# A change to a kernel

A Trainium2 kernel in raw Bass. Each change is traced through the code before it is run; then its result is given, and at the end why.

## The inputs

From the reference program:

~~~python
kernel_name = 'mk_adj_resnorm_d2_adj_r2_d81ae5'
_drawn_inputs = setup_inputs
def setup_inputs(seed: int=0):
    np.random.seed(seed)
    _w = jnp.asarray
    def _rec_inputs():
        import jax
        import jax.numpy as jnp
        _gk = jax.random.key(seed)
        x = -0.000125 + 0.9999 * jax.random.normal(jax.random.fold_in(_gk, 1), (128, 64, 512), jnp.float32)
        _w = (1.0 + jnp.arange(64, dtype=jnp.float32)) ** (-0.5)
        _w = _w / _w.mean()
        _pij = jnp.clip(0.125 * _w[:, None] * _w[None, :], 0.0, 1.0)
        _a = jax.random.uniform(jax.random.fold_in(_gk, 2), (64, 64)) < _pij
        adj = _a.astype(jnp.int32)
        return (x, adj)
    x, adj = _rec_inputs()
    def _L0_gnn_setup():
        import jax, jax.numpy as jnp
        import numpy as np
        B, N, E, H = (64, 256, 512, 16)
        DH = E // H
        key = jax.random.key(seed)
        ks = jax.random.split(key, 5)
        x = jax.random.normal(ks[0], (B, N, E), dtype=jnp.float32)
        Wqkv = jax.random.normal(ks[1], (E, 3 * E), dtype=jnp.float32) * 0.02
        bqkv = jnp.zeros((3 * E,), dtype=jnp.float32)
        Wproj = jax.random.normal(ks[2], (E, E), dtype=jnp.float32) * 0.02
        bproj = jnp.zeros((E,), dtype=jnp.float32)
        adj = jax.random.randint(ks[3], (N, N), 0, 2, dtype=jnp.int32)
        return {'x': x, 'Wqkv': Wqkv, 'bqkv': bqkv, 'Wproj': Wproj, 'bproj': bproj, 'adj': adj}
    _L0_gnn_all = _L0_gnn_setup()
    _L0_gnn_in = {k: v for k, v in _L0_gnn_all.items() if k in ('Wqkv', 'bqkv', 'Wproj', 'bproj')}
    del _L0_gnn_all
    def _L1_gnn_setup():
        import jax, jax.numpy as jnp
        import numpy as np
        B, N, E, H = (64, 256, 512, 16)
        DH = E // H
        key = jax.random.key(seed)
        ks = jax.random.split(key, 5)
        x = jax.random.normal(ks[0], (B, N, E), dtype=jnp.float32)
        Wqkv = jax.random.normal(ks[1], (E, 3 * E), dtype=jnp.float32) * 0.02
        bqkv = jnp.zeros((3 * E,), dtype=jnp.float32)
        Wproj = jax.random.normal(ks[2], (E, E), dtype=jnp.float32) * 0.02
        bproj = jnp.zeros((E,), dtype=jnp.float32)
        adj = jax.random.randint(ks[3], (N, N), 0, 2, dtype=jnp.int32)
        return {'x': x, 'Wqkv': Wqkv, 'bqkv': bqkv, 'Wproj': Wproj, 'bproj': bproj, 'adj': adj}
    _L1_gnn_all = _L1_gnn_setup()
    _L1_gnn_in = {k: v for k, v in _L1_gnn_all.items() if k in ('Wqkv', 'bqkv', 'Wproj', 'bproj')}
    del _L1_gnn_all
    return {'x': x, 'adj': adj, 'L0_gnn_Wqkv': _L0_gnn_in['Wqkv'], 'L0_gnn_bqkv': _L0_gnn_in['bqkv'], 'L0_gnn_Wproj': _L0_gnn_in['Wproj'], 'L0_gnn_bproj': _L0_gnn_in['bproj'], 'L1_gnn_Wqkv': _L1_gnn_in['Wqkv'], 'L1_gnn_bqkv': _L1_gnn_in['bqkv'], 'L1_gnn_Wproj': _L1_gnn_in['Wproj'], 'L1_gnn_bproj': _L1_gnn_in['bproj']}
def setup_inputs(seed=0):
    import zlib
    import numpy as np
    out = dict(_drawn_inputs(seed))
    spreads = {'L0_gnn_bqkv': (0.0, 0.1),
     'L0_gnn_bproj': (0.0, 0.1),
     'L1_gnn_bqkv': (0.0, 0.1),
     'L1_gnn_bproj': (0.0, 0.1)}
    factors = {}
    for name, (base, spread) in spreads.items():
        noise = np.random.default_rng([zlib.crc32(name.encode()), seed]).standard_normal(out[name].shape)
        drawn = base * np.exp(spread * noise) if base else spread * noise
        out[name] = jnp.asarray(drawn.astype(out[name].dtype))
    for name, factor in factors.items():
        out[name] = (out[name] * factor).astype(out[name].dtype)
    return out
~~~

## The kernel

This version passes the check below. Lines that stand in the diff are not repeated here, as marked.

~~~python
import numpy as np
import concourse.bass as bass
from concourse import mybir
from contextlib import ExitStack
FP32 = mybir.dt.float32
FP32R = mybir.dt.float32r
INT32 = mybir.dt.int32
ALU = mybir.AluOpType
ACT = mybir.ActivationFunctionType
AX = mybir.AxisListType
GRAPHS, NODES, E, H = 128, 64, 512, 16
DH = E // H
P = 128
LAYERS = 2
Q = 32
PAIRS = GRAPHS * NODES // P
GROUP = 4
TOK = GROUP * P
KT = E // P
HG = P // DH
HALVES = NODES // Q
SLOTS = LAYERS * PAIRS
AHEAD = 2 * GROUP
LOAD = AHEAD + 2
X_RING = 4
UNROLL = 2 * GROUP
LOOPS = PAIRS // UNROLL - 1
TILES = 2 * KT
QKA = [1, 3, 5, 7]
QKB = [2, 4, 6, TILES]
SCALE = float(DH) ** -0.5
EPS = 1e-5
MASKED = 3.0e38
LOADED = 16
def gnn_kernel(nc, x, adj, ident, eye, weights, out):
    ctx = ExitStack()
    with ctx:
        def sb(name, shape, dt=FP32):
            return ctx.enter_context(nc.sbuf_tensor(name, shape, dt))
        def pb(name, shape):
            return ctx.enter_context(nc.psum_tensor(name, shape, FP32))
        def sem(name):
            return ctx.enter_context(nc.semaphore(name))
        hidden = nc.dram_tensor("hidden", [PAIRS * P, E], FP32, kind="Internal").ap()
        sources = [x, hidden]
        targets = [hidden, out]
        w_stage = sb("w_stage", [P, KT, 2 * E])
        wqk_h = sb("wqk_h", [P, KT, 2 * E], FP32R)
        wqk_l = sb("wqk_l", [P, KT, 2 * E], FP32R)
        wv_h = sb("wv_h", [P, KT, E], FP32R)
        wv_l = sb("wv_l", [P, KT, E], FP32R)
        wp_h = sb("wp_h", [P, KT, E], FP32R)
        wp_l = sb("wp_l", [P, KT, E], FP32R)
        b_qk = sb("b_qk", [P, LAYERS, TILES])
        b_v = sb("b_v", [P, LAYERS, E])
        b_p = sb("b_p", [P, LAYERS, E])
        idn = sb("idn", [P, P])
        adj_i = sb("adj_i", [P, NODES], INT32)
        eye_s = sb("eye_s", [P, NODES])
        mask = sb("mask", [P, NODES])
        minus_half = sb("minus_half", [P, 1])
        x_in = [sb(f"x_in{b}", [P, E]) for b in range(4)]
        xt_h = [sb(f"xt_h{b}", [P, KT, TOK], FP32R) for b in range(2)]
        xt_l = [sb(f"xt_l{b}", [P, KT, TOK], FP32R) for b in range(2)]
        q_t = [sb(f"q_t{b}", [P, KT, TOK]) for b in range(2)]
        k_t = [sb(f"k_t{b}", [P, KT, TOK]) for b in range(2)]
        k_x = sb("k_x", [P, KT, HG, P])
        v_s = [sb(f"v_s{b}", [P, E]) for b in range(2)]
        t_s = sb("t_s", [P, H * NODES])
        e_s = sb("e_s", [P, H * NODES])
        p_t = sb("p_t", [P, H, 2, NODES])
        y_h = sb("y_h", [P, E], FP32R)
        y_l = sb("y_l", [P, E], FP32R)
        x_res = [sb(f"x_res{b}", [P, E]) for b in range(2)]
        z_out = [sb(f"z_out{b}", [P, E]) for b in range(2)]
        red = sb("red", [P, H * HALVES])
        red_x = sb("red_x", [P, H * HALVES])
        row_max = sb("row_max", [P, H * HALVES])
        row_sum = sb("row_sum", [P, H * HALVES])
        row_inv = sb("row_inv", [P, H * HALVES])
        stats = sb("stats", [P, 6])
        mean_var = sb("mean_var", [P, 2])
        var_eps = sb("var_eps", [P, 1])
        minus_mean = sb("minus_mean", [P, 1])
        rstd = sb("rstd", [P, 1])
        ps_s = pb("ps_s", [P, H * NODES])
        ps_qk = [pb(f"ps_qk{b}", [P, TOK]) for b in range(2)]
        ps_v = pb("ps_v", [P, E])
        ps_t = pb("ps_t", [P, KT * P])
        ps_y = pb("ps_y", [P, E])
        ps_z = pb("ps_z", [P, E])
        first_banks = [ps_t, ps_y, ps_z, ps_v]
# ... lines 93 to 110 stand in the diff
        s_done = sem("s_done")
        pv_done = sem("pv_done")
        proj_done = sem("proj_done")
        qk_kept = sem("qk_kept")
        xh_kept = sem("xh_kept")
        xt_kept = sem("xt_kept")
        kx_built = sem("kx_built")
        v_kept = sem("v_kept")
        masked = sem("masked")
        dve_step = sem("dve_step")
        shifted = sem("shifted")
        exp_done = sem("exp_done")
        inv_ready = sem("inv_ready")
        normed = sem("normed")
        pt_ready = sem("pt_ready")
        yh_kept = sem("yh_kept")
        yl_kept = sem("yl_kept")
        xb_ready = sem("xb_ready")
        z_ready = sem("z_ready")
        var_ready = sem("var_ready")
        pool_step = sem("pool_step")
        out_ready = sem("out_ready")
# ... lines 133 to 139 stand in the diff
                self.p = k % GROUP
                self.last = not isinstance(j, int) or layer * PAIRS + UNROLL * j + k
                self.fixed = isinstance(j, int)
            def count(self, plus=0, each=1):
                return self.j * (UNROLL * each) + each * (self.layer * PAIRS + self.k + plus)
            def ring(self, plus, size, more=0):
                c = (self.layer * PAIRS + self.k + plus) // size + 1 + more
                return self.j * (UNROLL // size * LOADED) + LOADED * c
            def tiles(self, t):
                g = (self.layer * PAIRS + self.k) // GROUP + 1
                return self.j * (UNROLL // GROUP * TILES) + TILES * g + t + 1
            def tile_pair(self, t):
                return GROUP * (1 + t // TILES) - self.p
            def has(self, plus):
                return not self.fixed or self.count(plus) < SLOTS
            def pair(self, plus):
                m = self.layer * PAIRS + self.k + plus
                if self.fixed:
                    m += UNROLL * self.j
                    return m // PAIRS, (m % PAIRS) * P
                return self.layer, self.j * (UNROLL * P) + (self.k + plus) * P
        def run_slots(eng, slot, between=None, loops=LOOPS):
            for layer in range(LAYERS):
                with eng.Fori(0, loops) as j:
                    for k in range(UNROLL):
                        slot(Slot(layer, j, k))
                for j in range(loops, PAIRS // UNROLL):
                    for k in range(UNROLL):
                        slot(Slot(layer, j, k))
# ... lines 169 to 187 stand in the diff
                sp.dma_start(w_stage[:, :, 0:E], w[:, :, 2 * E:3 * E]).then_inc(w_rest_in, LOADED)
                sp.dma_start(w_stage[:, :, E:2 * E], wp).then_inc(w_rest_in, LOADED)
            sp.sem_inc(stored[0], LOADED)
# ... lines 191 to 222 stand in the diff
                    layer, row = s.pair(LOAD)
# ... lines 224 to 230 stand in the diff
                    layer, row = s.pair(1)
                    if layer > 0:
                        sp.wait_ge(stored[(s.k + 1) % 2], s.ring(1 - PAIRS, 2, 1))
                        sp.sem_inc(passed, 1)
                    sp.dma_start(x_res[(s.k + 1) % 2][:], sources[layer][bass.ds(row, P), :]
                                 ).then_inc(res_loaded[(s.k + 1) % 2], LOADED)
                sp.wait_ge(out_ready, s.count(1) + Z_CREDIT)
                sp.sem_inc(passed, 1)
                layer, row = s.pair(0)
                sp.dma_start(targets[layer][bass.ds(row, P), :], z_out[s.k % 2][:]
                             ).then_inc(stored[s.k % 2], LOADED)
                if s.fixed and s.j == LOOPS and s.layer + 1 < LAYERS and s.k == GROUP:
                    wait_qk_split(sp, s.layer + 1)
                    load_w_rest(s.layer + 1)
            run_slots(sp, slot, loops=LOOPS - 1)
            for b in range(2):
                sp.wait_ge(stored[b], LOADED * (SLOTS // 2 + 1))
        @block.tensor
        def _(pe):
            def dense(ps, lhs_h, lhs_l, rhs_h, rhs_l):
                for t in range(KT):
                    nc.tensor.matmul(ps, lhs_l(t), rhs_h(t), start=(t == 0), stop=False)
                    nc.tensor.matmul(ps, lhs_h(t), rhs_l(t), start=False, stop=False)
                    last = nc.tensor.matmul(ps, lhs_h(t), rhs_h(t), start=False, stop=(t == KT - 1))
                return last
            def transpose_x(b, ps=ps_t):
                for t in range(KT):
                    last = nc.tensor.transpose(ps[:, t * P:(t + 1) * P], x_in[b][:, t * P:(t + 1) * P], idn[:])
                last.then_inc(t_done, 1)
            def qk_tile(t, par, count):
                par, t = (par + t // TILES) % 2, t % TILES
                c0 = E + t * P if t < KT else (t - KT) * P
                if isinstance(count, int) and count <= 2:
                    pass
                else:
                    pe.wait_ge(qk_kept, count - 2)
                dense(ps_qk[t % 2][:],
                      lambda r: wqk_h[:, r, c0:c0 + P], lambda r: wqk_l[:, r, c0:c0 + P],
                      lambda r: xt_h[par][:, r, :], lambda r: xt_l[par][:, r, :]).then_inc(qk_done, 1)
            def scores(par, p):
                for g in range(KT):
                    for nh in range(HALVES):
                        for qd in range(4):
                            b, mh = qd // 2, qd % 2
                            n0 = p * P + b * NODES + nh * Q
                            m0 = b * NODES + mh * Q
                            dst = ps_s[Q * qd:Q * qd + Q, :].rearrange("p (h c) -> p h c", h=H)
                            last = nc.tensor.matmul(
                                dst[:, HG * g:HG * g + HG, nh * Q:nh * Q + Q],
                                q_t[par][:, g, n0:n0 + Q], k_x[:, g, :, m0:m0 + Q],
                                start=True, stop=True)
                last.then_inc(s_done, 1)
            pe.wait_ge(ident_in, LOADED)
            for m in range(AHEAD):
                pe.wait_ge(x_loaded[m % 4], LOADED * (m // 4 + 1))
# ... lines 286 to 293 stand in the diff
            scores(0, 0)
            qk_tile(TILES, 0, TILES + 1)
            def slot(s):
                par = (s.k // GROUP) % 2
# ... lines 298 to 304 stand in the diff
                      lambda r: xt_h[par][:, r, tok], lambda r: xt_l[par][:, r, tok],
                      lambda r: wv_h[:, r, :], lambda r: wv_l[:, r, :]).then_inc(v_done, 1)
                if s.has(AHEAD):
                    pe.wait_ge(x_loaded[s.k % 4], s.ring(AHEAD, 4))
                    pe.wait_ge(xt_kept, s.count(AHEAD))
                    transpose_x(s.k % 4)
                if s.has(1):
                    if s.p == GROUP - 1:
                        pe.wait_ge(qk_kept, s.tiles(TILES - 1))
                    pe.wait_ge(kx_built, s.count(2))
                    pe.wait_ge(masked, s.count(1))
                    scores(((s.k + 1) // GROUP) % 2, (s.k + 1) % GROUP)
                pe.wait_ge(v_kept, s.count(1) + V_CREDIT)
                pe.wait_ge(pt_ready, s.count(1))
                pe.wait_ge(yl_kept, s.count(0) + YL_CREDIT)
                for g in range(KT):
                    for hh in range(HG):
                        h = HG * g + hh
                        last = nc.tensor.matmul(ps_y[DH * hh:DH * hh + DH, g * P:(g + 1) * P],
                                                v_s[s.k % 2][:, DH * h:DH * h + DH],
                                                p_t[:, h, :, :].rearrange("p b n -> p (b n)"),
                                                start=True, stop=True)
                last.then_inc(pv_done, 1)
                if s.has(s.tile_pair(QKB[s.p])):
# ... lines 329 to 338 stand in the diff
                      lambda r: y_h[:, r * P:(r + 1) * P], lambda r: y_l[:, r * P:(r + 1) * P],
                      lambda r: wp_h[:, r, :], lambda r: wp_l[:, r, :]).then_inc(proj_done, 1)
            run_slots(pe, slot)
        @block.scalar
        def _(act):
            def keep_qk(t, par, layer, count):
                par, t = (par + t // TILES) % 2, t % TILES
                act.wait_ge(qk_done, count)
                dst = k_t[par][:, t, :] if t < KT else q_t[par][:, t - KT, :]
                nc.scalar.activation(dst, ps_qk[t % 2][:], ACT.Identity,
                                     bias=b_qk[:, layer, t:t + 1]).then_inc(qk_kept, 1)
            def keep_xh(par, p, ps=ps_t):
                nc.scalar.copy(xt_h[par][:, :, p * P:(p + 1) * P],
                               ps[:].rearrange("p (t c) -> p t c", t=KT)).then_inc(xh_kept, 1)
            def build_kx(par, p):
                for hh in range(HG):
                    rows = slice(DH * hh, DH * hh + DH)
                    last = nc.scalar.copy(k_x[rows, :, hh, :], k_t[par][rows, :, p * P:(p + 1) * P])
# ... lines 357 to 377 stand in the diff
                if t == KT:
                    act.wait_ge(qk_kept, KT)
                    act.wait_ge(zeroed, 1)
                    build_kx(0, 0)
            split_w_v(0)
            act.wait_ge(s_done, 1)
            build_kx(0, 1)
            keep_qk(TILES, 0, 0, TILES + 1)
            act.wait_ge(shifted, 1)
            exp()
            split_w_proj(0)
            def slot(s):
                par = (s.k // GROUP) % 2
                a, b = QKA[s.p], QKB[s.p]
                if s.has(s.tile_pair(a)):
# ... lines 393 to 399 stand in the diff
                if s.fixed and s.j == LOOPS and s.k == UNROLL - 1 and s.layer + 1 < LAYERS:
                    act.wait_ge(v_done, PAIRS * (s.layer + 1))
                    split_w_v(s.layer + 1)
                act.wait_ge(pv_done, s.count(1))
                nc.scalar.copy(y_h[:], ps_y[:]).then_inc(yh_kept, 1)
                if s.has(2):
                    act.wait_ge(s_done, s.count(2))
                    if s.p == GROUP - 2:
                        act.wait_ge(qk_kept, s.tiles(KT - 1))
                    build_kx(((s.k + 2) // GROUP) % 2, (s.k + 2) % GROUP)
                if s.has(s.tile_pair(b)):
                    keep_qk(b, 1 - par, s.pair(s.tile_pair(b))[0], s.tiles(b))
                if s.has(1):
                    act.wait_ge(shifted, s.count(2))
                    exp()
            run_slots(act, slot, between=split_w_proj)
        @block.vector
        def _(dve):
            def across_halves(op, out_tile, first, expect):
                dve.wait_ge(dve_step, expect + first)
                for qd in range(4):
                    o = qd ^ 1
                    last = nc.vector.tensor_copy(red_x[Q * qd:Q * qd + Q, :], red[Q * o:Q * o + Q, :])
                last.then_inc(dve_step, 1)
                dve.wait_ge(dve_step, expect + first + 1)
                nc.vector.tensor_tensor(out_tile[:], red[:], red_x[:], op).then_inc(dve_step, 1)
                dve.wait_ge(dve_step, expect + first + 2)
            def blocks(t):
# ... lines 428 to 441 stand in the diff
            def invert_sum(steps):
                nc.vector.reduce_sum(red[:], blocks(e_s), axis=AX.X).then_inc(dve_step, 1)
                across_halves(ALU.add, row_sum, 4, steps)
                nc.vector.reciprocal(row_inv[:], row_sum[:]).then_inc(inv_ready, 1)
            def transpose_p():
                for b in range(2):
                    rows = slice(NODES * b, NODES * b + NODES)
                    last = nc.vector.transpose(p_t[rows, :, b, :],
                                               e_s[rows, :].rearrange("p (h c) -> p h c", h=H))
                last.then_inc(pt_ready, 1)
            def keep_xl(par, p, ps=ps_t):
# ... lines 453 to 463 stand in the diff
            nc.vector.memset(k_x[:], 0.0).then_inc(zeroed, 1)
# ... lines 465 to 487 stand in the diff
                par = (s.k // GROUP) % 2
# ... lines 489 to 507 stand in the diff
                dve.wait_ge(xb_ready, s.count(1))
                nc.vector.tensor_tensor(x_res[b][:], ps_z[:], x_res[b][:], ALU.add).then_inc(z_ready, 1)
                dve.wait_ge(z_ready, s.count(1) + Z_CREDIT)
                nc.vector.bn_stats(stats[:], x_res[b][:]).then_inc(var_ready, 1)
                dve.wait_ge(var_ready, s.count(0, 2) + 1)
                dve.sem_inc(passed, 1)
                nc.vector.bn_aggr(mean_var[:], stats[:]).then_inc(var_ready, 1)
                if s.has(1):
                    dve.wait_ge(normed, s.count(2))
                    dve.wait_ge(pv_done, s.count(1))
                    transpose_p()
            run_slots(dve, slot)
        @block.gpsimd
        def _(pool):
            def normalise():
                e = e_s[:].rearrange("p (c m) -> p c m", m=Q)
                nc.gpsimd.tensor_tensor(e, e, row_inv[:].unsqueeze(2).to_broadcast([P, H * HALVES, Q]),
# ... lines 525 to 544 stand in the diff
                b = s.k % 2
# ... lines 546 to 552 stand in the diff
                pool.wait_ge(var_ready, s.count(1, 2))
                pool.sem_inc(passed, 1)
                nc.gpsimd.tensor_scalar(var_eps[:], mean_var[:, 1:2], EPS, None, ALU.add).then_inc(pool_step, 1)
                nc.gpsimd.tensor_scalar(minus_mean[:], mean_var[:, 0:1], -1.0, None, ALU.mult).then_inc(pool_step, 1)
                pool.wait_ge(pool_step, s.count(0, POOL_STEPS) + 2)
                nc.gpsimd.tensor_tensor(rstd[:], var_eps[:], minus_half[:], ALU.pow).then_inc(pool_step, 1)
                pool.wait_ge(pool_step, s.count(0, POOL_STEPS) + 3)
                pool.wait_ge(stored[b], s.ring(-2, 2, 1))
                pool.sem_inc(passed, 1)
# ... lines 562 to 568 stand in the diff
    import concourse.bacc as bacc
    from concourse.bass_utils import run_bass_kernel_spmd
    nc = bacc.Bacc("TRN2", target_bir_lowering=False, num_devices=1)
    arrays = {}
    def give(name, a):
        a = np.ascontiguousarray(a)
        arrays[name] = a
        return nc.dram_tensor(name, a.shape, mybir.dt.from_np(a.dtype), kind="ExternalInput").ap()
    r = np.arange(P)
    c = np.arange(NODES)
    own = (c // Q * Q)[None, :] + (r % Q)[:, None] == ((r // Q % HALVES) * Q)[:, None] + (c % Q)[None, :]
    args = [
        give("x", np.asarray(x).reshape(GRAPHS * NODES, E)),
        give("adj", np.asarray(adj)),
        give("ident", np.eye(P, dtype=np.float32)),
        give("eye", own.astype(np.float32)),
        [[give("wqkv0", L0_gnn_Wqkv), give("bqkv0", L0_gnn_bqkv), give("wproj0", L0_gnn_Wproj), give("bproj0", L0_gnn_bproj)],
         [give("wqkv1", L1_gnn_Wqkv), give("bqkv1", L1_gnn_bqkv), give("wproj1", L1_gnn_Wproj), give("bproj1", L1_gnn_bproj)]],
    ]
    out = nc.dram_tensor("out", [GRAPHS * NODES, E], FP32, kind="ExternalOutput").ap()
    gnn_kernel(nc, *args, out)
    result = run_bass_kernel_spmd(nc, [arrays], core_ids=[0])
    return result.results[0]["out"].reshape(GRAPHS, NODES, E)
~~~

## The check

Each version is built for the chip and then run in the instruction-level simulator with its race detector on. The run must end, and the outputs must be finite and agree with the reference within bounds. A version can fail by a data race, a semaphore race, a deadlock, NaN or inf, wrong values, a read of memory that it has not written, or a refusal by the build. The simulator fills memory that was never written with NaN and refuses most reads of bytes that still belong to an earlier tile.

## Change 1, to the kernel above

~~~diff
--- before.py
+++ after.py
@@ -93,18 +93,19 @@
         ident_in = sem("ident_in")
         const_in = sem("const_in")
         bias_in = sem("bias_in")
-        wqk_in = [sem(f"wqk_in{t}") for t in range(KT)]
+        wk_in = sem("wk_in")
+        wq_in = sem("wq_in")
         w_rest_in = sem("w_rest_in")
         x_loaded = [sem(f"x_loaded{b}") for b in range(4)]
         res_loaded = [sem(f"res_loaded{b}") for b in range(2)]
         stored = [sem(f"stored{b}") for b in range(2)]
         zeroed = sem("zeroed")
         mask_step = sem("mask_step")
-        wqk_high = sem("wqk_high")
-        wqk_low_p = sem("wqk_low_p")
-        wqk_low_d = sem("wqk_low_d")
-        w_rest_high = sem("w_rest_high")
-        w_rest_low = sem("w_rest_low")
+        w_high = sem("w_high")
+        wk_low = sem("wk_low")
+        wq_low = sem("wq_low")
+        wv_low = sem("wv_low")
+        wp_low = sem("wp_low")
         qk_done = sem("qk_done")
         v_done = sem("v_done")
         t_done = sem("t_done")
@@ -133,7 +134,8 @@
         V_CREDIT = YL_CREDIT = Z_CREDIT = 1
         SOFTMAX_STEPS = 6
         POOL_STEPS = 3
-        POOL_SPLITS, DVE_SPLITS = (0, 2), (1, 3)
+        W_HIGHS = 4
+        Q_COLS, K_COLS = slice(0, E), slice(E, 2 * E)
         class Slot:
             def __init__(self, layer, j, k):
                 self.layer, self.j, self.k = layer, j, k
@@ -169,19 +171,21 @@
                 if between is not None and layer + 1 < LAYERS:
                     between(layer + 1)
         def wait_qk_split(eng, layer):
-            eng.wait_ge(wqk_low_p, len(POOL_SPLITS) * (layer + 1))
-            eng.wait_ge(wqk_low_d, len(DVE_SPLITS) * (layer + 1))
+            eng.wait_ge(wk_low, layer + 1)
+            eng.wait_ge(wq_low, layer + 1)
         block = ctx.enter_context(nc.Block())
         passed = sem("passed")
         CONSTS = 5 * LOADED
         @block.sync
         def _(sp):
-            def load_x(layer, row, b, count):
+            def load_x(layer, row, b):
                 sp.dma_start(x_in[b][:], sources[layer][bass.ds(row, P), :]).then_inc(x_loaded[b], LOADED)
-            def load_w_qk(layer):
+            def load_w_k(layer):
                 w = weights[layer][0].rearrange("(t p) n -> p t n", p=P)
-                for t in range(KT):
-                    sp.dma_start(w_stage[:, t, :], w[:, t, 0:2 * E]).then_inc(wqk_in[t], LOADED)
+                sp.dma_start(w_stage[:, :, K_COLS], w[:, :, E:2 * E]).then_inc(wk_in, LOADED)
+            def load_w_q(layer):
+                w = weights[layer][0].rearrange("(t p) n -> p t n", p=P)
+                sp.dma_start(w_stage[:, :, Q_COLS], w[:, :, 0:E]).then_inc(wq_in, LOADED)
             def load_w_rest(layer):
                 w = weights[layer][0].rearrange("(t p) n -> p t n", p=P)
                 wp = weights[layer][2].rearrange("(t p) n -> p t n", p=P)
@@ -191,32 +195,24 @@
             sp.sem_inc(stored[1], LOADED)
             sp.dma_start(idn[:], ident).then_inc(ident_in, LOADED)
             for m in range(4):
-                load_x(0, m * P, m, m)
-            load_w_qk(0)
-            sp.dma_start(eye_s[:], eye).then_inc(const_in, LOADED)
-            for b in range(2):
-                for mh in range(HALVES):
-                    r = Q * (HALVES * b + mh)
-                    src = adj.rearrange("(a n) m -> n a m", a=HALVES)[:, :, Q * mh:Q * mh + Q]
-                    dst = adj_i[r:r + Q, :].rearrange("p (a m) -> p a m", a=HALVES)
-                    sp.dma_start(dst, src).then_inc(const_in, LOADED)
-            with nc.allow_non_contiguous_dma(reason="biases by partition, once"):
-                for layer in range(LAYERS):
-                    b = weights[layer][1]
-                    sp.dma_start(b_qk[:, layer, 0:KT], b[E:2 * E].rearrange("(t p) -> p t", p=P)).then_inc(bias_in, LOADED)
-                    sp.dma_start(b_qk[:, layer, KT:TILES], b[0:E].rearrange("(t p) -> p t", p=P)).then_inc(bias_in, LOADED)
-                    sp.dma_start(b_v[:, layer, :], b[2 * E:3 * E].unsqueeze(0).to_broadcast([P, E])).then_inc(bias_in, LOADED)
-                    sp.dma_start(b_p[:, layer, :], weights[layer][3].unsqueeze(0).to_broadcast([P, E])).then_inc(bias_in, LOADED)
+                load_x(0, m * P, m)
+            load_w_k(0)
+            for m in range(4, 8):
+                sp.wait_ge(t_done, m - 3)
+                load_x(0, m * P, m % 4)
+            load_w_q(0)
             sp.dma_start(x_res[0][:], sources[0][0:P, :]).then_inc(res_loaded[0], LOADED)
-            for m in range(4, LOAD):
+            for m in range(8, LOAD):
                 sp.wait_ge(t_done, m - 3)
-                load_x(0, m * P, m % 4, m)
+                load_x(0, m * P, m % 4)
             wait_qk_split(sp, 0)
             load_w_rest(0)
             def slot(s):
                 if s.fixed and s.j == LOOPS and s.layer + 1 < LAYERS and s.k == 0:
-                    sp.wait_ge(w_rest_low, 2 * (s.layer + 1))
-                    load_w_qk(s.layer + 1)
+                    sp.wait_ge(wv_low, s.layer + 1)
+                    sp.wait_ge(wp_low, s.layer + 1)
+                    load_w_k(s.layer + 1)
+                    load_w_q(s.layer + 1)
                 if s.has(LOAD):
                     sp.wait_ge(t_done, s.count(LOAD - 3))
                     sp.sem_inc(passed, 1)
@@ -224,7 +220,7 @@
                     if layer > 0:
                         sp.wait_ge(stored[s.k % 2], s.ring(LOAD - PAIRS, 2, 1))
                         sp.sem_inc(passed, 1)
-                    load_x(layer, row, (s.k + LOAD) % 4, None)
+                    load_x(layer, row, (s.k + LOAD) % 4)
                 if s.has(1):
                     sp.wait_ge(out_ready, s.count(0) + Z_CREDIT)
                     sp.sem_inc(passed, 1)
@@ -286,8 +282,11 @@
                 if m >= len(first_banks):
                     pe.wait_ge(xt_kept, m + 1 - len(first_banks))
                 transpose_x(m % 4, first_banks[m % len(first_banks)])
-            wait_qk_split(pe, 0)
             for t in range(TILES):
+                if t == 0:
+                    pe.wait_ge(wk_low, 1)
+                if t == KT:
+                    pe.wait_ge(wq_low, 1)
                 qk_tile(t, 0, t + 1)
             pe.wait_ge(qk_kept, TILES)
             pe.wait_ge(kx_built, 1)
@@ -298,7 +297,7 @@
                 if s.has(s.tile_pair(QKA[s.p])):
                     qk_tile(QKA[s.p], 1 - par, s.tiles(QKA[s.p]))
                 if s.k == 0:
-                    pe.wait_ge(w_rest_low, 2 * s.layer + 1)
+                    pe.wait_ge(wv_low, s.layer + 1)
                 pe.wait_ge(v_kept, s.count(0) + V_CREDIT)
                 tok = slice(s.p * P, s.p * P + P)
                 dense(ps_v[:],
@@ -329,10 +328,12 @@
                     if s.p == GROUP - 1:
                         pe.wait_ge(xt_kept, s.count(AHEAD + 1))
                         if s.fixed and s.k == GROUP - 1 and s.layer + 1 < LAYERS:
-                            wait_qk_split(pe, s.layer + 1)
+                            pe.wait_ge(wk_low, s.layer + 2)
+                    if QKB[s.p] == KT and s.fixed and s.k > GROUP and s.layer + 1 < LAYERS:
+                        pe.wait_ge(wq_low, s.layer + 2)
                     qk_tile(QKB[s.p], 1 - par, s.tiles(QKB[s.p]))
                 if s.k == 0:
-                    pe.wait_ge(w_rest_low, 2 * s.layer + 2)
+                    pe.wait_ge(wp_low, s.layer + 1)
                 pe.wait_ge(yl_kept, s.count(1) + YL_CREDIT)
                 pe.wait_ge(z_ready, s.count(0) + Z_CREDIT)
                 dense(ps_z[:],
@@ -357,21 +358,39 @@
                 last.then_inc(kx_built, 1)
             def exp():
                 nc.scalar.activation(e_s[:], t_s[:], ACT.Exp, scale=SCALE).then_inc(exp_done, 1)
-            def split_w_qk(layer):
-                for t in range(KT):
-                    act.wait_ge(wqk_in[t], LOADED * (layer + 1))
-                    nc.scalar.copy(wqk_h[:, t, :], w_stage[:, t, :]).then_inc(wqk_high, 1)
+            def split_w_k(layer):
+                act.wait_ge(wk_in, LOADED * (layer + 1))
+                nc.scalar.copy(wqk_h[:, :, K_COLS], w_stage[:, :, K_COLS]).then_inc(w_high, 1)
+            def split_w_q(layer):
+                act.wait_ge(wq_in, LOADED * (layer + 1))
+                nc.scalar.copy(wqk_h[:, :, Q_COLS], w_stage[:, :, Q_COLS]).then_inc(w_high, 1)
             def split_w_v(layer):
                 act.wait_ge(w_rest_in, 2 * LOADED * (layer + 1))
-                nc.scalar.copy(wv_h[:], w_stage[:, :, 0:E]).then_inc(w_rest_high, 1)
+                nc.scalar.copy(wv_h[:], w_stage[:, :, 0:E]).then_inc(w_high, 1)
             def split_w_proj(layer):
                 if layer:
                     act.wait_ge(proj_done, PAIRS * layer)
-                nc.scalar.copy(wp_h[:], w_stage[:, :, E:2 * E]).then_inc(w_rest_high, 1)
+                nc.scalar.copy(wp_h[:], w_stage[:, :, E:2 * E]).then_inc(w_high, 1)
+            act.dma_start(eye_s[:], eye).then_inc(const_in, LOADED)
+            for b in range(2):
+                for mh in range(HALVES):
+                    r = Q * (HALVES * b + mh)
+                    src = adj.rearrange("(a n) m -> n a m", a=HALVES)[:, :, Q * mh:Q * mh + Q]
+                    dst = adj_i[r:r + Q, :].rearrange("p (a m) -> p a m", a=HALVES)
+                    act.dma_start(dst, src).then_inc(const_in, LOADED)
+            with nc.allow_non_contiguous_dma(reason="biases by partition, once"):
+                for layer in range(LAYERS):
+                    b = weights[layer][1]
+                    act.dma_start(b_qk[:, layer, 0:KT], b[E:2 * E].rearrange("(t p) -> p t", p=P)).then_inc(bias_in, LOADED)
+                    act.dma_start(b_qk[:, layer, KT:TILES], b[0:E].rearrange("(t p) -> p t", p=P)).then_inc(bias_in, LOADED)
+                    act.dma_start(b_v[:, layer, :], b[2 * E:3 * E].unsqueeze(0).to_broadcast([P, E])).then_inc(bias_in, LOADED)
+                    act.dma_start(b_p[:, layer, :], weights[layer][3].unsqueeze(0).to_broadcast([P, E])).then_inc(bias_in, LOADED)
             for m in range(AHEAD):
+                if m == GROUP:
+                    split_w_k(0)
                 act.wait_ge(t_done, m + 1)
                 keep_xh(m // GROUP, m % GROUP, first_banks[m % len(first_banks)])
-            split_w_qk(0)
+            split_w_q(0)
             act.wait_ge(bias_in, 4 * LAYERS * LOADED)
             for t in range(TILES):
                 keep_qk(t, 0, 0, t + 1)
@@ -393,7 +412,8 @@
                     keep_qk(a, 1 - par, s.pair(s.tile_pair(a))[0], s.tiles(a))
                 if s.fixed and s.k == GROUP - 1 and s.layer + 1 < LAYERS:
                     act.wait_ge(qk_done, TILES * PAIRS // GROUP * (s.layer + 1))
-                    split_w_qk(s.layer + 1)
+                    split_w_k(s.layer + 1)
+                    split_w_q(s.layer + 1)
                 if s.has(AHEAD):
                     act.wait_ge(t_done, s.count(AHEAD + 1))
                     keep_xh(par, s.p)
@@ -428,14 +448,15 @@
                 return t[:].rearrange("p (c m) -> p c m", m=Q)
             def per_row(t):
                 return t[:].unsqueeze(2).to_broadcast([P, H * HALVES, Q])
-            def add_mask(steps):
+            def add_mask():
                 nc.vector.tensor_tensor(t_s[:].rearrange("p (h c) -> p h c", h=H),
                                         ps_s[:].rearrange("p (h c) -> p h c", h=H),
                                         mask[:].unsqueeze(1).to_broadcast([P, H, NODES]),
                                         ALU.add).then_inc(masked, 1)
-            def subtract_max(count, steps):
+            def reduce_max(count):
                 dve.wait_ge(masked, count)
                 nc.vector.reduce_max(red[:], blocks(t_s), axis=AX.X).then_inc(dve_step, 1)
+            def subtract_max(steps):
                 across_halves(ALU.max, row_max, 1, steps)
                 nc.vector.tensor_tensor(blocks(t_s), blocks(t_s), per_row(row_max),
                                         ALU.subtract).then_inc(shifted, 1)
@@ -453,11 +474,11 @@
                 cols = slice(p * P, (p + 1) * P)
                 nc.vector.tensor_tensor(xt_l[par][:, :, cols], ps[:].rearrange("p (t c) -> p t c", t=KT),
                                         xt_h[par][:, :, cols].bitcast(FP32), ALU.subtract).then_inc(xt_kept, 1)
-            def split_qk_low(layer):
-                for t in DVE_SPLITS:
-                    dve.wait_ge(wqk_high, KT * layer + t + 1)
-                    nc.vector.tensor_tensor(wqk_l[:, t, :], w_stage[:, t, :], wqk_h[:, t, :].bitcast(FP32),
-                                            ALU.subtract).then_inc(wqk_low_d, 1)
+            def low_part(low, stage, high):
+                return nc.vector.tensor_tensor(low, stage, high.bitcast(FP32), ALU.subtract)
+            def split_k_low(layer):
+                dve.wait_ge(w_high, W_HIGHS * layer + 1)
+                low_part(wqk_l[:, :, K_COLS], w_stage[:, :, K_COLS], wqk_h[:, :, K_COLS]).then_inc(wk_low, 1)
             dve.sem_inc(v_kept, V_CREDIT)
             dve.sem_inc(yl_kept, YL_CREDIT)
             dve.sem_inc(z_ready, Z_CREDIT)
@@ -465,23 +486,27 @@
             nc.vector.memset(minus_half[:], -0.5).then_inc(mask_step, 1)
             for b in range(2):
                 nc.vector.memset(p_t[NODES * b:NODES * b + NODES, :, 1 - b, :], 0.0).then_inc(mask_step, 1)
+            for m in range(AHEAD):
+                if m == GROUP:
+                    split_k_low(0)
+                dve.wait_ge(xh_kept, m + 1)
+                keep_xl(m // GROUP, m % GROUP, first_banks[m % len(first_banks)])
             dve.wait_ge(const_in, CONSTS)
             nc.vector.tensor_tensor(mask[:], adj_i[:], eye_s[:], ALU.add).then_inc(mask_step, 1)
             dve.wait_ge(mask_step, 4)
             nc.vector.tensor_scalar(mask[:], mask[:], 0.0, -1.0, ALU.is_gt, ALU.add).then_inc(mask_step, 1)
             dve.wait_ge(mask_step, 5)
             nc.vector.tensor_scalar(mask[:], mask[:], MASKED, None, ALU.mult).then_inc(mask_step, 1)
-            for m in range(AHEAD):
-                dve.wait_ge(xh_kept, m + 1)
-                keep_xl(m // GROUP, m % GROUP, first_banks[m % len(first_banks)])
-            split_qk_low(0)
             dve.wait_ge(mask_step, 6)
             dve.wait_ge(s_done, 1)
-            add_mask(0)
-            subtract_max(1, 0)
+            add_mask()
+            reduce_max(1)
+            subtract_max(0)
             dve.wait_ge(bias_in, 4 * LAYERS * LOADED)
             dve.wait_ge(exp_done, 1)
             invert_sum(0)
+            dve.wait_ge(w_high, W_HIGHS)
+            low_part(wp_l[:], w_stage[:, :, E:2 * E], wp_h[:]).then_inc(wp_low, 1)
             dve.wait_ge(normed, 1)
             transpose_p()
             def slot(s):
@@ -489,19 +514,20 @@
                 b = s.k % 2
                 dve.wait_ge(v_done, s.count(1))
                 nc.vector.tensor_tensor(v_s[b][:], ps_v[:], b_v[:, s.layer, :], ALU.add).then_inc(v_kept, 1)
+                if s.fixed and s.k == GROUP - 1 and s.layer + 1 < LAYERS:
+                    split_k_low(s.layer + 1)
                 if s.has(AHEAD):
                     dve.wait_ge(xh_kept, s.count(AHEAD + 1))
                     keep_xl(par, s.p)
-                if s.fixed and s.k == GROUP - 1 and s.layer + 1 < LAYERS:
-                    split_qk_low(s.layer + 1)
                 steps = s.count(1, SOFTMAX_STEPS)
                 if s.has(1):
                     dve.wait_ge(s_done, s.count(2))
-                    add_mask(steps)
+                    add_mask()
+                    reduce_max(s.count(2))
                 dve.wait_ge(yh_kept, s.count(1))
                 nc.vector.tensor_tensor(y_l[:], ps_y[:], y_h[:].bitcast(FP32), ALU.subtract).then_inc(yl_kept, 1)
                 if s.has(1):
-                    subtract_max(s.count(2), steps)
+                    subtract_max(steps)
                     dve.wait_ge(exp_done, s.count(2))
                     invert_sum(steps)
                 dve.wait_ge(proj_done, s.count(1))
@@ -525,20 +551,17 @@
                                         ALU.mult).then_inc(normed, 1)
             def low_part(low, stage, high):
                 return nc.gpsimd.tensor_tensor(low, stage, high.bitcast(FP32), ALU.subtract)
-            def split_qk_low(layer):
-                for t in POOL_SPLITS:
-                    pool.wait_ge(wqk_high, KT * layer + t + 1)
-                    low_part(wqk_l[:, t, :], w_stage[:, t, :], wqk_h[:, t, :]).then_inc(wqk_low_p, 1)
-            def split_rest_low(layer):
-                pool.wait_ge(w_rest_high, 2 * layer + 1)
-                low_part(wv_l[:], w_stage[:, :, 0:E], wv_h[:]).then_inc(w_rest_low, 1)
-                pool.wait_ge(w_rest_high, 2 * layer + 2)
-                low_part(wp_l[:], w_stage[:, :, E:2 * E], wp_h[:]).then_inc(w_rest_low, 1)
+            def split_q_low(layer):
+                pool.wait_ge(w_high, W_HIGHS * layer + 2)
+                low_part(wqk_l[:, :, Q_COLS], w_stage[:, :, Q_COLS], wqk_h[:, :, Q_COLS]).then_inc(wq_low, 1)
+            def split_v_low(layer):
+                pool.wait_ge(w_high, W_HIGHS * layer + 3)
+                low_part(wv_l[:], w_stage[:, :, 0:E], wv_h[:]).then_inc(wv_low, 1)
             pool.sem_inc(out_ready, Z_CREDIT)
-            split_qk_low(0)
+            split_q_low(0)
             pool.wait_ge(bias_in, 4 * LAYERS * LOADED)
             pool.wait_ge(mask_step, 1)
-            split_rest_low(0)
+            split_v_low(0)
             pool.wait_ge(inv_ready, 1)
             normalise()
             def slot(s):
@@ -546,7 +569,9 @@
                 pool.wait_ge(res_loaded[b], s.ring(0, 2))
                 nc.gpsimd.tensor_tensor(x_res[b][:], x_res[b][:], b_p[:, s.layer, :], ALU.add).then_inc(xb_ready, 1)
                 if s.fixed and s.k == GROUP - 1 and s.layer + 1 < LAYERS:
-                    split_qk_low(s.layer + 1)
+                    split_q_low(s.layer + 1)
+                if s.fixed and s.k == UNROLL - 1 and s.layer + 1 < LAYERS:
+                    split_v_low(s.layer + 1)
                 if s.has(1):
                     pool.wait_ge(inv_ready, s.count(2))
                     normalise()
@@ -562,7 +587,8 @@
                 nc.gpsimd.tensor_scalar(z_out[b][:], x_res[b][:], minus_mean[:], rstd[:],
                                         ALU.add, ALU.mult).then_inc(out_ready, 1)
                 if s.fixed and s.k == UNROLL - 1 and s.layer + 1 < LAYERS:
-                    split_rest_low(s.layer + 1)
+                    pool.wait_ge(w_high, W_HIGHS * (s.layer + 2))
+                    low_part(wp_l[:], w_stage[:, :, E:2 * E], wp_h[:]).then_inc(wp_low, 1)
             run_slots(pool, slot)
 def kernel(x, adj, L0_gnn_Wqkv, L0_gnn_bqkv, L0_gnn_Wproj, L0_gnn_bproj,
            L1_gnn_Wqkv, L1_gnn_bqkv, L1_gnn_Wproj, L1_gnn_bproj):
~~~

### Trace

1. The diff in order.
 - Semaphores: `wqk_in[t]` becomes `wk_in` and `wq_in`. The high counters merge into `w_high`. The low counters become `wk_low`, `wq_low`, `wv_low`, `wp_low`.
 - Constants: `W_HIGHS = 4`, `Q_COLS`, `K_COLS`. `wait_qk_split` waits on `wk_low` and `wq_low`.
 - Sync queue: `w_stage` is loaded by column half, x tiles 4 to 7 come between the halves, and constants and biases leave this queue.
 - Tensor: the single `wait_qk_split(pe, 0)` becomes `wk_low` at tile 0 and `wq_low` at tile 4. Layer-change waits are split, and `wv_low`/`wp_low` guard V and projection.
 - Scalar: issues the constant DMAs; `split_w_k(0)` sits at m == 4, `split_w_q(0)` after the loop.
 - Vector: `split_k_low(0)` moves inside the `keep_xl` loop, the mask moves after it, `reduce_max` is separated, and layer 0's `wp_l` is built here.
 - Pool: writes the Q and V low parts, and `wp_l` for layer 1.

2. `w_high` values. Scalar increments it in order K, Q, V, projection: 1, 2, 3, 4, then 5, 6, 7, 8. Vector waits 1, 4 and 5; Pool waits 2, 3, 6, 7 and 8. One strict FIFO engine makes all the increments, so each value names one copy. Closed by `W_HIGHS * layer + n`.

3. Does the shared stage get overwritten early? `load_w_rest(0)` follows `wait_qk_split(sp, 0)`, so both low subtractions are done, and each of those followed its high copy. Layer 1's loads wait `wv_low` 1 and `wp_low` 1. `load_w_rest(1)` waits 2 and 2. The stage is safe.

4. Two engines increment `wp_low`: Vector makes 1, Pool makes 2. Can they swap? Pool waits `w_high` 8. Scalar's `split_w_proj(1)` waits `proj_done` 64, and PE reached that only after `wp_low` 1. The sync queue's wait for 1 also precedes its loading of the data behind Pool's increment. The order is fixed.

5. Layer change, j = 7. At k = 3 PE runs tile 7 of group 15, making `qk_done` 128. Scalar waits 128 and copies K then Q; Vector waits `w_high` 5. PE's tile 8 (tile 0 of the next group, K columns) waits `wk_low` 2. Tile 4, the first to use Q columns, is QKB at k = 5, where `QKB[s.p] == KT` and `s.k > GROUP` hold, so `wq_low` 2 is waited for. Tile 3 at k = 5 needs only K columns. These weights are guarded.

6. Is there a cycle in the prologue? The sync queue needs `t_done` 1 to 4 for x tiles 4 to 7, and PE gives these from tiles 0 to 3. Scalar at m = 4 needs `wk_in`, issued already. Vector at m = 4 needs `w_high` 1. PE at m = 4 to 7 needs `xt_kept` 1 to 4, which precede `split_k_low(0)` on Vector. Vector's wait for `w_high` 4 comes after `shifted` and `exp_done`, and `shifted` is the last signal Scalar waits for before `split_w_proj(0)`. No cycle. `const_in` totals five DMAs and `bias_in` eight, both waited for in full, and plain DMAs from the Scalar queue are legal.

7. At k = 7 of layer 0, Pool's `split_v_low(1)` comes before `normalise`. It needs `w_high` 7, so Scalar's `split_w_v(1)`, which needs `v_done` 64 and the rest load. PE produces `v_done` 64 early in slot 7 without Pool's new result. The sync queue loads the rest at its k = 4. No cycle there either.

8. The removed `wait_qk_split(pe, 0)` has to be checked for what else it ordered. The old text was:
 `for m in range(AHEAD): ... keep_xl(...)` followed by `split_qk_low(0)`, whose increments were `wqk_low_d`.
 PE's old wait for `wqk_low_d` 2 therefore stood behind all eight `keep_xl` writes. Now Vector runs `keep_xl` m = 0..3, then `split_k_low(0)` with `wk_low` 1, then `keep_xl` m = 4..7. So `wk_low` 1 covers only `xt_l[0]`.

9. Are the first eight tiles safe? `qk_tile(t, 0, t + 1)` with t = 0..7 reads `xt_h[0]` and `xt_l[0]`, columns of m = 0..3. PE waited `xt_kept` 4 before transposing m = 7, covering exactly those. Safe.

10. What about `qk_tile(TILES, 0, TILES + 1)`? With t = 8, `par = (0 + 8 // 8) % 2 = 1`. It reads `xt_h[1][:, r, :]` and `xt_l[1][:, r, :]`, all 512 columns, written by m = 4..7. It needs `xt_kept` 8. PE's waits after the last transpose are `wk_low` 1, `wq_low` 1, `qk_kept` up to 8, `kx_built` 1, and `qk_kept` 7 inside the tile.

11. Does one of those imply `xt_kept` 8 indirectly?
 - `qk_kept` and `kx_built` come from Scalar, after all eight `keep_xh`, so `xt_h[1]` is ready. Scalar's own Vector wait there is only `zeroed` 1, from the memset before Vector's loop.
 - `wq_low` comes from Pool, which waited only `w_high` 2, made by Scalar.
 - `wk_low` 1 precedes `keep_xl` m = 4.
 - `x_loaded` and `bias_in` say nothing about Vector's later work.
 No path leads from `keep_xl(1, 0..3)` to this PE read. The prologue between `transpose_x` and `scores(0, 0)` is fully printed and has no other wait. Vector writes `xt_l[1]` while PE may read it: an unordered pair in SBUF.

12. Does slot 0 recover the order? `qk_tile(1, 1, 10)` reads `xt_l[1]` again behind `qk_kept` 8. Then the V matmuls write `ps_v` behind `wv_low` 1 and the initial `v_kept` credit. `first_banks[3]` is `ps_v`, which `keep_xl` m = 7 reads. `wv_low` comes from Pool after Scalar's V copy, so it does not cover that read. The first later `xt_kept` wait, for 8, stands before the slot's transpose, after these accesses. The Trainium skill's PSUM page warns that a TensorE write and a VectorE read of one bank and quadrant at once raise an error, so a second exposed pair exists. In steady state `pe.wait_ge(xt_kept, s.count(AHEAD + 1))` guards tile 8; the prologue has no such line.

13. Could elapsed time hide it? Eight dense tiles and several copies lie between, so Vector has probably finished and values may be right. That is no ordering, and the race detector runs. `reduce_max` before `y_l` keeps its order through `masked`, and `across_halves` still waits for `dve_step`, so it adds no fault.

14. Weighing: weights, stage reuse, counters and progress all hold. The one fault is the dropped transitive wait: PE's first read of `xt_l[1]` in `qk_tile(TILES, ...)` against Vector's `keep_xl` m = 4..7, followed by `ps_v` in slot 0. It is missing from the ordering on every schedule, and the `xt_l[1]` pair is met first. The forecast is a data race.

Verdict before the run: it fails with a data race (chance of passing: 7 in 100).

### Result

The version failed with a data race.

~~~text
RaceCondition: Single-core race (core 0)
READ(xt_l1) without proper synchronization with prior op WRITE(xt_l1) which is DVE instruction #10, but this READ is only synchronized with DVE instructions through #9.
Prior Instruction I-5344 : DVE TensorTensor wait:S[xh_kept]>=5 out=[dt.float32r@xt_l1_set:[[2048, 128], [512, 4], [1, 128]]] in=[dt.float32@ps_t_set:[[512, 128], [1, 512]], dt.float32@xt_h1_set:[[2048, 128], [512, 4], [1, 128]]] op=AluOpType.subtract  update:S[xt_kept]++1
Current Instruction I-1068 :  PE Matmult out=[dt.float32@ps_qk0_set:[[512, 128], [1, 512]]] in=[dt.float32r@xt_l1_set:[[2048, 128], [1, 512]], dt.float32r@wqk_h_set+512:[[4096, 128], [1, 128]]] start_tensor_calc=False stop_tensor_calc=False tile_size=(128, 128) tile_position=(0, 0) 
~~~

## Trying a fix

Steps 10 and 11 found it. Vector's #10, waiting `xh_kept` 5, is `keep_xl` for m = 4; #9 is `split_k_low(0)`. The Matmult reading `xt_l1` is `qk_tile(TILES, 0, TILES + 1)`, covered only through `wk_low` 1. It needs `xt_kept` 8.

~~~diff
--- before.py
+++ after.py
@@ -292,4 +292,5 @@
             pe.wait_ge(kx_built, 1)
             scores(0, 0)
+            pe.wait_ge(xt_kept, AHEAD)
             qk_tile(TILES, 0, TILES + 1)
             def slot(s):
~~~

`xt_kept` reaches `AHEAD` = 8 only after all eight `keep_xl`, so the wait orders tile 8, the read in slot 0 and the write of `ps_v`. Vector's loop needs `xh_kept` 8 and `w_high` 1, both made by Scalar before it needs any tile product from PE, so no cycle arises. Later increments follow the counted ones on Vector. The remaining risk is a fault elsewhere in the change that the first race hid. Chance of passing: 90 in 100.

The patched version passed the check.

The run confirms that one wait for `xt_kept` 8 before tile 8 is enough for the check; the patched version was not run on a chip. It cures the fault, keeps the whole change, and gives up only an overlap of tile 8 with unfinished `keep_xl` calls, which was never safe. Tiles 0 to 7 and `scores(0, 0)` stay free of it. The line could also stand before `scores(0, 0)`, with more order than needed.

## Why change 1 failed

The rule comes from the message: the read must be synchronized with the write. Before the change, `split_qk_low(0)` followed all eight `keep_xl` calls, so `wait_qk_split(pe, 0)`, with `wqk_low_d` at 2, ordered them all.

A chip is exposed too: the Trainium skill's architecture page says engines run in parallel, ordered only by semaphores, and calls unsynced access to one memory a real hazard.

The trace in hindsight. The forecast was right. Steps 8 to 11 decided it and hold: the reach of `wk_low` 1 was recounted, the `par` of tile 8 was worked out, and every other wait was tested for a path to `xt_kept` 8.
Step 12's second pair, the V matmuls' write of `ps_v` against `keep_xl` m = 7, follows from the code but is not named by the message (not run alone). The patched version does not have it, since the wait for `xt_kept` 8 precedes slot 0. Step 13's "Vector has probably finished" is a guess that no run shows. The pass shows the weight splits, stage reuse and counters of steps 2 to 7 acceptable to the simulator.

To carry over. When a producer's signal is moved earlier in its queue, or one wait is split into narrower ones, list every buffer that the old wait also ordered by position. Check that each later access that conflicts with an access the old wait covered is still ordered after it, by one wait or a chain of waits. That takes in the next ring buffer's first read, and also a write over a buffer that the producer's queue still reads, as with `ps_v`.
